# A change to a kernel

A Trainium2 kernel in raw Bass. Each change is traced through the code before it is run; then its result is given, and at the end why.

## The inputs

The reference program's inputs, by name, type and shape:

~~~text
L0_attn_x: float32 [4, 1024, 128]
L0_attn_Wq: float32 [128, 128]
L0_attn_bq: float32 [128]
L0_attn_Wk: float32 [128, 128]
L0_attn_bk: float32 [128]
L0_attn_Wv: float32 [128, 128]
L0_attn_bv: float32 [128]
L0_attn_Wo: float32 [128, 128]
L0_attn_bo: float32 [128]
L0_ffn_ew: float32 [6, 3]
L0_ffn_act_w: float32 [6]
L0_ffn_We: float32 [20, 128, 128]
L0_ffn_be: float32 [20, 128]
L0_ffn_Wq: float32 [6, 128, 128]
L0_ffn_Wk: float32 [6, 128, 128]
L0_ffn_Wv: float32 [6, 128, 128]
L0_ffn_Wo: float32 [6, 128, 128]
L0_ffn_ln_g: float32 [128]
L0_ffn_ln_b: float32 [128]
~~~

## The kernel

This version passes the check below. Parts that the changes do not touch are left out, as marked.

~~~python
from contextlib import ExitStack
import concourse.bass as bass
from concourse import mybir
F32 = mybir.dt.float32
BF16 = mybir.dt.bfloat16
ALU = mybir.AluOpType
ACT = mybir.ActivationFunctionType
AX = mybir.AxisListType
D = 128
B = 4
S = 1024
NODES = 6
MAX_PREV = 5
HEADS = 8
DH = 16
TERMS = 6
KR = TERMS * DH
KM = KR + 3
GROUP = 4
NB = S // 128
ATTN_STEPS = 2 * B
STEPS = ATTN_STEPS + NODES * B
SLOTS = 32
# ... lines 24 to 30 left out
def has_proj(g):
    return 0 <= g + 2 < STEPS
# ... lines 33 to 92 left out
G0 = -2
# ... lines 94 to 104 left out
def wait(eng, sem, v):
    if not isinstance(v, int) or v > 0:
        eng.wait_ge(sem, v)
LOOPS = [(1, 4), (9, 10)]
def iterations(eng, body, first=G0, last=STEPS):
    g = first
    while g <= last:
        loop = next((l for l in LOOPS if l[0] == g), None)
        if loop:
            with eng.Fori(0, loop[1]) as pair:
                body(g, pair)
                body(g + 1, pair)
            g += 2 * loop[1]
        else:
            body(g, None)
            g += 1
def edges():
    first = 0
# ... lines 123 to 128 left out
def preln_attention_cell(nc, x, Wq, bq, Wk, bk, Wv, bv, Wo, bo, ew, act_w, We, be, fWq, fWk, fWv, fWo, ln_g, ln_b, out):
    EDGES = edges()
    A_COLS = 3 * D + 3
    O_COLS = 2 * D + 1
    SETS = 2 + NODES
    def dram(name, shape, dt=F32):
        return nc.dram_tensor(name, shape, dt).ap()
    set_a = dram("set_a", [SETS, D, A_COLS])
    set_v = dram("set_v", [SETS, D, D])
    set_o = dram("set_o", [SETS, D, O_COLS])
    xt = dram("xt", [4 + 4 * NODES, D, S])
    resid = dram("resid", [2 * STEPS, D, S])
# ... lines 141 to 146 left out
    with ExitStack() as ctx:
# ... lines 148 to 153 left out
        k_aug = sb("k_aug", [128, 2, HEADS, S], BF16)
        q_aug = sb("q_aug", [128, 2, HEADS, S], BF16)
        probs = sb("probs", [128, PRING, GROUP, 512])
        v_sb = sb("v_sb", [128, 2, NB, HEADS, 32])
# ... lines 158 to 163 left out
        q1 = sb("q1", [128, S])
        k32 = sb("k32", [128, S])
        q32 = sb("q32", [128, S])
# ... lines 167 to 173 left out
        ctx_t = sb("ctx_t", [128, 2, 2, S])
        den = sb("den", [128, 2 * GROUP * S // 128])
        rden = sb("rden", [128, 2 * GROUP * S // 128])
        rden_b = sb("rden_b", [128, 2, S])
        res_sb = sb("res_sb", [128, S])
        node_t = sb("node_t", [128, S])
        xtok = sb("xtok", [128, NB, D])
        xhat = sb("xhat", [128, NB, D])
        stats = sb("stats", [128, NB, 6])
        mv = sb("mv", [128, NB, 2])
        var = sb("var", [128, NB])
        rest_t = sb("rest_t", [128, S])
        sd = sb("sd", [128, NB])
        rstd = sb("rstd", [128, NB])
        ident = sb("ident", [128, 128])
        identb = sb("identb", [128, 128], BF16)
        gain = sb("gain", [128, D])
        shift = sb("shift", [128, D])
        sc = psum("sc", [128, 3, 512])
        ring = psum("ring", [128, 2, 2, 512])
        acc = psum("acc", [128, 512])
# ... lines 195 to 207 stand in the diff
        ew_b = prep[:, 896:896 + 3 * NODES]
        aw_b = prep[:, 920:920 + NODES]
        be_c = prep[:, 928:928 + 20]
        be_rows = prep[0:20, 2688:2688 + D]
        bes = prep[:, 950:950 + 2 * NODES]
        vb = prep[:, 964:964 + NODES]
        bvo = prep[:, 972:974]
        bo_col = prep[:, 974:975]
# ... lines 216 to 222 stand in the diff
            mrow_dram mrow_loaded0 mrow_loaded1 parts_stored aug_loaded0 aug_loaded1
            den_stored den_loaded rden_done rden_stored rden_loaded ctx_done ctx_step q1_stored node_stored loaded x1_loaded
            tok_stored tok_step var_ready sd_done rstd_done xhat_done xt_stored final_step final_stored""".split()
        s = {n: sem(n) for n in names}
        ring_free = [s["ring_free0"], s["ring_free1"]]
# ... lines 228 to 230 left out
        def ring_use(g, use):
            at = ring_uses(g).index(use)
            return at, (TOTAL[g]["ring"] + at) % 2
        def claim(pe, g, pair, use):
            at, r = ring_use(g, use)
# ... lines 236 to 239 left out
            wait(pe, ring_free[r], v)
            return ring[:, r]
        def filled(eng, g, pair, use):
            at, r = ring_use(g, use)
            eng.wait_ge(s["ring_full"], value("ring", g, pair, at + 1))
            return ring[:, r], ring_free[r]
        def evacuated(eng, g, pair, use):
            at, r = ring_use(g, use)
            v = (TOTAL[g]["ring"] + at) // 2 + 1
            if pair is not None:
                v = v + (TOTAL[g + 2]["ring"] - TOTAL[g]["ring"]) // 2 * pair
            eng.wait_ge(ring_free[r], v)
            if eng.engine == mybir.EngineType.SP and pair is not None:
                eng.sem_inc(s["sp_tick"], 1)
        def evacuated_before(eng, g, pair):
            n = TOTAL[g]["ring"] - 1
            v = n // 2 + 1
            if pair is not None:
                v = v + (TOTAL[g + 2]["ring"] - TOTAL[g]["ring"]) // 2 * pair
# ... lines 259 to 317 stand in the diff
                    eng.sem_inc(s["sp_tick"], 1)
            def weight_set(step):
                if isinstance(step, int):
                    return step % 2 if step < ATTN_STEPS else 2 + (step - ATTN_STEPS) // B
                return (step - ATTN_STEPS) // B + 2
# ... lines 323 to 332 left out
            def loads_for(g, pair):
                if has_proj(g):
                    st = g + 2 if pair is None else pair * 2 + (g + 2)
                    sp.dma_start(xk[:, :], xt[source(st, "k")]).then_inc(s["loaded"], 16)
                    sp.dma_start(xq[:, :], xt[source(st, "q")]).then_inc(s["loaded"], 16)
                    sp.dma_start(w_a[:, :], set_a[weight_set(st)]).then_inc(s["loaded"], 16)
                if has_max(g):
                    st = g + 1 if pair is None else pair * 2 + (g + 1)
                    sp.dma_start(xv[:, :], xt[source(st, "v")]).then_inc(s["loaded"], 16)
                    sp.dma_start(w_v[:, :], set_v[weight_set(st)]).then_inc(s["loaded"], 16)
                if has_out(g):
                    st = g - 1 if pair is None else pair * 2 + (g - 1)
                    sp.dma_start(w_o[:, :], set_o[weight_set(st)]).then_inc(s["loaded"], 16)
                    at = st if g - 1 < ATTN_STEPS else st + STEPS
                    sp.dma_start(res_sb[:, :], resid[at]).then_inc(s["loaded"], 16)
            def aug_loads(g, hg):
                par = g % 2
                heads = slice(GROUP * hg, GROUP * hg + GROUP)
                src_k = parts_k[par][:, heads].rearrange("a h d t -> a d h t")
                src_q = parts_q[par][:, heads].rearrange("a h d t -> a d h t")
                for t, (pk, pq) in enumerate([(0, 0), (0, 1), (0, 2), (1, 0), (1, 1), (2, 0)]):
                    sp.dma_start(k_aug[DH * t:DH * t + DH, par, heads, :], src_k[pk]).then_inc(aug_loaded[hg], 16)
                    sp.dma_start(q_aug[DH * t:DH * t + DH, par, heads, :], src_q[pq]).then_inc(aug_loaded[hg], 16)
# ... lines 356 to 364 left out
            def body(g, pair):
                par = g % 2
# ... lines 367 to 379 left out
                if has_out(g):
# ... lines 381 to 383 left out
                    for j in range(GROUP):
                        src = rdens.rearrange("(g h) t -> h g t", g=2)[j:j + 1]
                        sp.dma_start(rden_b[32 * j:32 * j + 32, :, :], src.broadcast_to([32, 2, S])).then_inc(s["rden_loaded"], 16)
                if has_proj(g):
                    st = g + 2 if pair is None else pair * 2 + (g + 2)
                    evacuated(sp, g, pair, ("q1", 0))
                    sp.dma_start(resid[st + STEPS], q1[:, :]).then_inc(s["q1_stored"], 16)
                    hold(sp, s["k_split"], value("proj", g, pair, 1))
                    sp.dma_start(parts_k[par].rearrange("a h d t -> (h d) a t"), ksp[:, :, :]).then_inc(s["parts_stored"], 16)
                    hold(sp, s["q_split"], value("proj", g, pair, 1))
                    sp.dma_start(parts_q[par].rearrange("a h d t -> (h d) a t"), qsp[:, :, :]).then_inc(s["parts_stored"], 16)
                if has_out(g):
                    evacuated(sp, g, pair, ("out", 0))
                    st = g - 1 if pair is None else pair * 2 + (g - 1)
                    if tail(g) == "":
                        if g - 1 < ATTN_STEPS:
                            sp.dma_start(resid[st + 1], node_t[:, :]).then_inc(s["node_stored"], 16)
                        else:
                            sp.dma_start(xt[st], node_t[:, :]).then_inc(s["node_stored"], 16)
# ... lines 403 to 409 left out
                if tail(g):
                    b = (g - 1) // 2 if pair is None else pair + (g - 1) // 2
                    if tail(g) == "mid":
                        evacuated(sp, g, pair, ("t1", 0))
                        sp.dma_start(x1_tok[b], xtok[:, :, :]).then_inc(s["tok_stored"], 16)
                        evacuated(sp, g, pair, ("t2", 0))
                        sp.dma_start(xt[b + 4], rest2).then_inc(s["xt_stored"], 16)
# ... lines 417 to 422 stand in the diff
                        evacuated(sp, g, pair, ("q", 0))
                        hold(sp, s["q1_stored"], value("proj", g, pair, 16, 16))
                    if has_max(g):
                        evacuated(sp, g, pair, ("v", 0))
                    if has_out(g):
                        evacuated(sp, g, pair, ("out", 0))
                    if has_out(g) and tail(g) == "":
                        hold(sp, s["node_stored"], node_value(g, pair))
                    if tail(g) == "mid":
# ... lines 432 to 438 stand in the diff
            def node_value(g, pair):
                n = sum(1 for i in range(G0, g + 1) if has_out(i) and tail(i) == "")
                if pair is None:
                    return 16 * n
                per = sum(1 for i in (g + 1, g + 2) if has_out(i) and tail(i) == "")
                return 16 * n + 16 * per * pair
            rest2 = rest_t[:, :]
            res_tok = rest_t[:, :].rearrange("p (k d) -> p k d", k=NB)
            loads_for(G0, None)
            for g in range(G0, LOOPS[1][0]):
                body(g, None)
            iterations(sp, body, LOOPS[1][0])
            hold(sp, s["final_stored"], 16 * B)
            hold(sp, s["node_stored"], node_value(STEPS, None))
# ... lines 453 to 514 stand in the diff
                    last = pe.matmul(region[:, half, :], w, src[:, 512 * half:512 * half + 512], start=True, stop=True)
                last.then_inc(s["ring_full"], 1)
            def chore(g, pair, use):
                kind, hg = use
                if kind == "k":
# ... lines 520 to 550 left out
                else:
# ... lines 552 to 556 left out
                    for k in range(NB):
                        src = node_t[:, 128 * k:128 * k + 128] if kind == "t1" else xhat[:, k, :]
                        last = pe.transpose(region[:, k // 4, 128 * (k % 4):128 * (k % 4) + 128], src, ident[:, :])
                    last.then_inc(s["ring_full"], 1)
            def score(g, pair, n, j):
                i = 4 * n + j
                before = i - 2 if i >= 3 else (-1, 0, -2)[i]
                wait(pe, s["exp_done"], value("scores", g, pair, before))
                hg, qh, kc = n // 16, n // 8 % 2, n % 8
                h = GROUP * hg + j
                pe.matmul(sc[:, i % 3, :], k_aug[0:KM, g % 2, h, 128 * kc:128 * kc + 128],
                          q_aug[0:KM, g % 2, h, 512 * qh:512 * qh + 512], start=True, stop=True).then_inc(s["scores_ready"], 1)
            def max_scores(g, pair, u):
                hg, qb, h = u // 32, u % 32 // 4, u // 32 * GROUP + u % 4
                region = claim(pe, g, pair, ("max", u))
                par = (g + 1) % 2
# ... lines 573 to 576 left out
            def pv(g, pair, t):
                par, t_in = (g % 2, t) if t >= 0 else ((g - 1) % 2, t + SLOTS)
                hg, kc = t_in // 16, t_in % 8
                pe.wait_ge(s["exp_done"], value("scores", g, pair, 4 * (t + 1)))
                if kc == 0:
                    wait(pe, s["acc_free"], value("acc", g, pair, t_in // 8 + has_out(g)))
# ... lines 583 to 586 left out
            def body(g, pair):
                for n in range(SLOTS):
                    for use in chores(g, n):
                        chore(g, pair, use)
                    if has_max(g) and n % 16 == 0:
                        pe.wait_ge(aug_loaded[n // 16], aug_value(g, pair))
                    if has_b(g) and n % 16 == 0:
                        pe.wait_ge(mrow_loaded[n // 16], mrow_value(g, pair))
                    for half in range(2):
                        if has_b(g):
                            score(g, pair, n, 2 * half)
                            score(g, pair, n, 2 * half + 1)
                        if has_max(g):
                            max_scores(g, pair, 2 * n + half)
                    for t in pv_slots(g, n):
                        pv(g, pair, t)
            def aug_value(g, pair):
                v = 16 * 2 * TERMS * (g + 2)
# ... lines 605 to 618 stand in the diff
                    region, free = filled(act, g, pair, use)
                    wait(act, s["k_split"], value("proj", g, pair))
                    act.activation(k32[:, :], flat(region), ACT.Identity, bias=w_a[:, 3 * D + 2:3 * D + 3]).then_inc(free, 1)
                elif kind == "q1":
                    region, free = filled(act, g, pair, use)
                    if g > G0:
                        act.wait_ge(s["q1_stored"], value("proj", g, pair, 0, 16))
                    act.activation(q1[:, :], flat(region), ACT.Identity, bias=w_a[:, 3 * D:3 * D + 1]).then_inc(free, 1)
                elif kind == "q":
                    region, free = filled(act, g, pair, use)
                    wait(act, s["q_split"], value("proj", g, pair))
                    act.activation(q32[:, :], flat(region), ACT.Identity, bias=w_a[:, 3 * D + 1:3 * D + 2]).then_inc(free, 1)
                elif kind == "v":
# ... lines 632 to 634 left out
                    act.activation(v_sb[:, (g + 1) % 2].rearrange("p k h e -> p (k h) e")[:, :, 0:DH],
                                   flat(region).rearrange("p (a e) -> p a e", e=DH), ACT.Copy).then_inc(free, 1)
                elif kind == "mrow":
                    region, free = filled(act, g, pair, use)
                    wait(act, s["mrow_dram"], value("mrow", g, pair, (0 if hg else int(has_b(g))) * 16 - 16, 16))
                    act.activation(mrow_sb[:, hg, :], flat(region)[0:3 * GROUP, :], ACT.Copy).then_inc(free, 1)
                elif kind == "t2":
                    region, free = filled(act, g, pair, use)
                    act.activation(rest_t[:, :], flat(region), ACT.Copy).then_inc(free, 1)
            def body(g, pair):
                for n in range(SLOTS):
                    for use in chores(g, n):
                        chore(g, pair, use)
                    if n == AT_DEN and has_out(g):
                        context(g, pair, (g - 1) % 2, 3, 2, 0)
                    if n in (10, 18, 26) and has_b(g):
                        q = n // 8 - 1
                        context(g, pair, g % 2, q, 8 * (q + 1) + 2 * has_out(g), q + has_out(g))
                    if has_b(g):
                        if n >= PRING or has_out(g):
                            act.wait_ge(s["pv_done"], value("pv", g, pair, n - PRING + 1 + 2 * has_out(g)))
                        for j in range(GROUP):
                            i = 4 * n + j
                            act.wait_ge(s["scores_ready"], value("scores", g, pair, i + 1))
                            act.activation(probs[:, n % PRING, j, :], sc[:, i % 3, :], ACT.Exp).then_inc(s["exp_done"], 1)
                    if tail(g) and n == AT_T1 + 6:
                        act.wait_ge(s["var_ready"], value("tail", g, pair, B + 1))
                        act.activation(sd[:, :], var[:, :], ACT.Sqrt).then_inc(s["sd_done"], 1)
            def context(g, pair, par, q, pvs, nth):
# ... lines 664 to 670 stand in the diff
            pool.wait_ge(s["prep_id"], 1)
            pool.affine_select(out=ident[:, :], in_=ident[:, :], compare_op=ALU.not_equal, fill=1.0, base=0,
                               pattern=[[-1, 128]], channel_multiplier=1).then_inc(s["prep_id"], 1)
# ... lines 674 to 685 stand in the diff
                pool.wait_ge(step, first + 1)
                pool.tensor_tensor(tmp, src, parts[0], ALU.subtract).then_inc(step, 1)
                pool.wait_ge(step, first + 2)
                pool.sem_inc(s["pool_tick"], 1)
                pool.tensor_copy(parts[1], tmp).then_inc(step, 1)
                pool.wait_ge(step, first + 3)
                pool.tensor_tensor(parts[2], tmp, parts[1], ALU.subtract).then_inc(done, 1)
            def m_split(g, pair, hg, nth):
                if hg:
                    evacuated_before(pool, g, pair)
                else:
# ... lines 697 to 703 stand in the diff
                part = ctx_t[:, (g - 1) % 2, :, :]
                pool.tensor_tensor(part, part, rden_b[:, :, :], ALU.mult).then_inc(s["ctx_done"], 1)
            def body(g, pair):
                if has_b(g):
                    m_split(g, pair, 1, 0)
                if has_proj(g):
                    for use, src, parts, step, done in (("k", k32, ksp, "k_step", "k_split"), ("q", q32, qsp, "q_step", "q_split")):
                        evacuated(pool, g, pair, (use, 0))
                        if g > G0:
                            pool.wait_ge(s["parts_stored"], value("proj", g, pair, 0, 32))
                        if use == "q":
                            pool.wait_ge(s["k_split"], value("proj", g, pair, 1))
                            if has_out(g):
                                pool.wait_ge(s["ctx_done"], value("out", g, pair, 1))
                        split(src[:, :], [parts[:, a, :] for a in range(3)], rest[:, :], s[step],
                              value("proj", g, pair, 0, 3), s[done])
                        if use == "k" and has_out(g):
                            context(g, pair)
                elif has_out(g):
# ... lines 723 to 770 stand in the diff
                    for c, edge in enumerate(EDGES):
                        for w, dst in ((1, bes[:, 2 * c:2 * c + 1]), (2, bes[:, 2 * c + 1:2 * c + 2]),
                                       (0, st_a[:, 2 + c, 3 * D:3 * D + 1])):
                            e = edge[w]
                            last = dve.tensor_scalar(dst, out1[:, e:e + 1], ew_b[:, 3 * c + w:3 * c + w + 1], None, ALU.mult)
                elif kind == "wt":
                    for h in range(2):
                        src = out1[:, 64 * h:64 * h + 64].rearrange("p (a e) -> p a e", e=8)
                        if i == 2:
                            dst = st_v[:, h, :]
                        else:
                            dst = st_a[:, h, D * (1 + i):D * (2 + i)]
# ... lines 783 to 791 left out
                elif kind == "bo":
                    dve.wait_ge(s["prep_step"], 2)
# ... lines 794 to 800 left out
                elif kind == "wkk":
                    last = dve.tensor_copy(st_a[:, 2 + i, 2 * D:3 * D], out1)
                elif kind == "wvv":
                    last = dve.tensor_copy(st_v[:, 2 + i, :], out1)
                elif kind == "cols":
                    dve.tensor_copy(st_a[:, 2 + i, 3 * D + 2:3 * D + 3], out1[:, 0:1])
                    last = dve.tensor_copy(vb[:, i:i + 1], out1[:, 1:2])
# ... lines 808 to 819 stand in the diff
                    region, free = filled(dve, g, pair, ("t1", 0))
                    dve.tensor_copy(xtok[:, :, :].rearrange("p k d -> p (k d)"), flat(region)).then_inc(free, 1)
                elif 1 <= k0 <= 4:
                    if k0 == 1:
                        evacuated(dve, g, pair, ("t1", 0))
# ... lines 825 to 828 left out
                elif k0 == 5:
                    dve.wait_ge(s["tok_step"], value("tail", g, pair, 1, 2))
                    dve.sem_inc(s["dve_tick"], 1)
# ... lines 832 to 837 left out
                elif k0 == 8:
                    dve.wait_ge(s["sd_done"], value("tail", g, pair, B + 1))
                    dve.reciprocal(rstd[:, :], sd[:, :]).then_inc(s["rstd_done"], 1)
                    dve.wait_ge(s["rstd_done"], value("tail", g, pair, 1))
                    if tail(g) == "last":
                        wait(dve, s["final_stored"], value("last", g, pair, 0, 16))
# ... lines 844 to 846 left out
                elif k0 == 10 and tail(g) == "last":
                    dve.wait_ge(s["xhat_done"], value("tail", g, pair, 1))
                    dve.tensor_tensor(xhat[:, :, :], xhat[:, :, :], gain[:, :].rearrange("p (o d) -> p o d", o=1).broadcast_to([128, NB, D]),
                                      ALU.mult).then_inc(s["final_step"], 1)
# ... lines 851 to 857 left out
            def body(g, pair):
                for n in range(SLOTS):
                    if n == AT_OUT and has_out(g):
                        region, free = filled(dve, g, pair, ("out", 0))
                        dve.scalar_tensor_tensor(node_t[:, :], flat(region), w_o[:, 2 * D:2 * D + 1], res_sb[:, :],
                                                 ALU.mult, ALU.add).then_inc(free, 1)
                    if n == AT_RDEN and has_out(g):
                        dve.wait_ge(s["den_loaded"], value("out", g, pair, 16, 16))
                        dve.reciprocal(rden[:, :], den[:, :]).then_inc(s["rden_done"], 1)
                    if tail(g):
                        tail_part(g, pair, n)
                    if has_max(g):
                        for u in (2 * n, 2 * n + 1):
                            region, free = filled(dve, g, pair, ("max", u))
                            dve.tensor_reduce(mx[:, u // 32, u % 32 // 4, u % 4:u % 4 + 1], region, AX.XY, ALU.max).then_inc(free, 1)
# ... lines 873 to 890 left out
~~~

## The check

Each version is built for the chip and then run in the instruction-level simulator with its race detector on. The run must end, and the outputs must be finite and agree with the reference within bounds. A version can fail by a data race, a semaphore race, a deadlock, NaN or inf, wrong values, a read of memory that it has not written, or a refusal by the build. The simulator fills memory that was never written with NaN and refuses most reads of bytes that still belong to an earlier tile.

## Change 1, to the kernel above

~~~diff
--- before.py
+++ after.py
@@ -195,13 +195,14 @@
         raw = probs[:, :, :, :].rearrange("p a b c -> p (a b c)")[:, 0:(4 + 7 * NODES) * D].rearrange(
             "p (m d) -> p m d", d=D)
         prep = v_sb[:, :, :, :, :].rearrange("p a b c d -> p (a b c d)")
-        st_a = q_aug[:, 0, :, :].rearrange("p a b -> p (a b)").bitcast(F32)[:, 0:SETS * A_COLS].rearrange(
-            "p (s c) -> p s c", s=SETS)
-        st_v = q_aug[:, 1, 0:2, :].rearrange("p a b -> p (a b)").bitcast(F32).rearrange("p (s c) -> p s c", s=SETS)
-        st_o = q_aug[:, 1, 2:4, :].rearrange("p a b -> p (a b)").bitcast(F32)[:, 0:2 * O_COLS].rearrange(
-            "p (s c) -> p s c", s=2)
-        st_z = q_aug[:, 1, 4:8, :].rearrange("p a b -> p (a b)").bitcast(F32)[:, 0:NODES * O_COLS].rearrange(
-            "p (s c) -> p s c", s=NODES)
+        half_q = q_aug[:, 1, :, :].rearrange("p a b -> p (a b)").bitcast(F32)
+        half_k = k_aug[:, 1, :, :].rearrange("p a b -> p (a b)").bitcast(F32)
+        st_a = half_q[:, 0:SETS * A_COLS].rearrange("p (s c) -> p s c", s=SETS)
+        st_o = half_q[:, SETS * A_COLS:SETS * A_COLS + 2 * O_COLS].rearrange("p (s c) -> p s c", s=2)
+        st_v = half_k[:, 0:SETS * D].rearrange("p (s c) -> p s c", s=SETS)
+        st_z = half_k[:, SETS * D:SETS * D + NODES * O_COLS].rearrange("p (s c) -> p s c", s=NODES)
+        x_in = [ctx_t[:, b // 2, b % 2, :].rearrange("p (k d) -> p k d", k=NB) for b in range(B)]
+        x_out = [rden_b[:, 0, :], rden_b[:, 1, :], node_t[:, :], rest_t[:, :]]
         ones_col = prep[:, 2561:2562]
         wek_t, wev_t, wo_t = prep[:, 0:D], prep[:, D:2 * D], prep[:, 2 * D:3 * D]
         wo_c = prep[:, 3 * D:7 * D].rearrange("p (t j e) -> p t j e", t=4, j=4)
@@ -216,7 +217,7 @@
         rows = prep[0:1, 1024:1024 + NODES * D]
         brow = prep[0:1, 2048:2048 + 4 * D].rearrange("p (w h c) -> p w h c", w=2, h=2)
         one = prep[0:1, 2560:2561]
-        names = """prep_in prep_jobs prep_evac prep_made prep_stored prep_zero prep_ones prep_zeroed prep_cleared
+        names = """prep_in1 prep_in2 prep_x_stored prep_ln prep_jobs prep_evac prep_made prep_stored prep_zero prep_ones prep_zeroed prep_cleared
             prep_id prep_x prep_norm prep_step ones_set consts
             scores_ready exp_done pv_done acc_ready acc_free ring_full ring_free0 ring_free1
             k_split q_split m_split k_step q_step m_step pool_tick dve_tick sp_tick
@@ -259,59 +260,72 @@
             eng.wait_ge(ring_free[n % 2], v)
         def flat(region):
             return region.rearrange("p a b -> p (a b)")
-        JOBS = [("be", 0)] + [("wt", w) for w in range(3)] + [("bcol", 0), ("wo_t", 0), ("bo", 0)] + [("wo_c", t) for t in range(4)]
+        JOBS = [("wt", w) for w in range(3)] + [("bcol", 0), ("x_t", 0), ("xhat_t", 0)]
+        FIRST_JOBS = len(JOBS)
+        JOBS += [("x_t", 1), ("xhat_t", 1), ("wo_t", 0), ("bo", 0)] + [("wo_c", t) for t in range(4)] + [("be", 0)]
         JOBS += [(kind, c) for c in range(NODES) for kind in ("wek_t", "wev_t", "wkk", "wvv", "cols", "row")]
-        JOBS += [(kind, b) for b in range(B) for kind in ("x_t", "xhat_t")]
+        JOBS += [(kind, b) for b in (2, 3) for kind in ("x_t", "xhat_t")]
         job_at = {j: n for n, j in enumerate(JOBS)}
-        N_PREP_IN = 4 + 7 * NODES + 7 + 4
-        N_STORED = 2 * B + 3 + 3 * NODES
+        N_IN1 = 3 + 4
+        N_IN2 = 7 + 7 * NODES + 1
+        N_STORED1 = 4
+        N_STORED = 2 * B + 2 + 3 + 3 * NODES
         @block.sync
         def _(sp):
-            n_in = 0
-            def load(dst, src):
-                nonlocal n_in
-                sp.dma_start(dst, src).then_inc(s["prep_in"], 16)
-                n_in += 1
-            for n, w in enumerate((Wq, Wk, Wv, Wo)):
-                load(raw[:, n, :], w)
+            def load(dst, src, part):
+                sp.dma_start(dst, src).then_inc(s[f"prep_in{part}"], 16)
+            def x_store(b, what):
+                sp.wait_ge(s["prep_evac"], job_at[what, b] + 1)
+                dst, m = (resid[2 * b], 2 * b) if what == "x_t" else (xt[b], 2 * b + 1)
+                sp.dma_start(dst, x_out[m % 4]).then_inc(s["prep_x_stored"], 16)
+            for b in range(B):
+                sp.dma_start(x_in[b], x[b].rearrange("(k p) d -> p k d", p=128)).then_inc(s["prep_x"], 16)
+                if b == 0:
+                    for n, w in enumerate((Wq, Wk, Wv)):
+                        load(raw[:, n, :], w, 1)
+                    sp.wait_ge(s["prep_zero"], 1)
+                    for w, bias in enumerate((bq, bk)):
+                        for h in range(2):
+                            load(brow[:, w, h, :].rearrange("p (a e) -> p a e", e=DH)[:, :, 0:8],
+                                 bias[64 * h:64 * h + 64].rearrange("(o a e) -> o a e", o=1, e=8), 1)
+            load(raw[:, 3, :], Wo, 2)
+            load(be_rows, be, 2)
+            load(bvo[:, 0:1], bv.rearrange("(d o) -> d o", o=1), 2)
+            load(bvo[:, 1:2], bo.rearrange("(d o) -> d o", o=1), 2)
+            load(ew_b, ew.rearrange("(o c) w -> o (c w)", o=1).partition_broadcast(128), 2)
+            load(aw_b, act_w.rearrange("(o c) -> o c", o=1).partition_broadcast(128), 2)
+            load(gain[:, :], ln_g.rearrange("(o c) -> o c", o=1).partition_broadcast(128), 2)
+            load(shift[:, :], ln_b.rearrange("(o c) -> o c", o=1).partition_broadcast(128), 2)
             for c, (eq, ek, ev) in enumerate(EDGES):
                 for n, w in enumerate((We[eq], We[ek], We[ev], fWq[c], fWk[c], fWv[c], fWo[c])):
-                    load(raw[:, 4 + 7 * c + n, :], w)
-            sp.wait_ge(s["prep_zero"], 1)
-            load(be_rows, be)
-            load(bvo[:, 0:1], bv.rearrange("(d o) -> d o", o=1))
-            load(bvo[:, 1:2], bo.rearrange("(d o) -> d o", o=1))
-            load(ew_b, ew.rearrange("(o c) w -> o (c w)", o=1).partition_broadcast(128))
-            load(aw_b, act_w.rearrange("(o c) -> o c", o=1).partition_broadcast(128))
-            load(gain[:, :], ln_g.rearrange("(o c) -> o c", o=1).partition_broadcast(128))
-            load(shift[:, :], ln_b.rearrange("(o c) -> o c", o=1).partition_broadcast(128))
-            for w, bias in enumerate((bq, bk)):
-                for h in range(2):
-                    load(brow[:, w, h, :].rearrange("p (a e) -> p a e", e=DH)[:, :, 0:8],
-                         bias[64 * h:64 * h + 64].rearrange("(o a e) -> o a e", o=1, e=8))
-            assert n_in == N_PREP_IN
-            for b in range(B):
-                if b:
-                    sp.wait_ge(s["prep_evac"], job_at["x_t", b - 1] + 1)
-                    sp.wait_ge(s["prep_norm"], b)
-                sp.dma_start(xtok[:, :, :], x[b].rearrange("(k p) d -> p k d", p=128)).then_inc(s["prep_x"], 16)
-                sp.wait_ge(s["prep_evac"], job_at["x_t", b] + 1)
-                sp.dma_start(resid[2 * b], k32[:, :]).then_inc(s["prep_stored"], 16)
-                sp.wait_ge(s["prep_evac"], job_at["xhat_t", b] + 1)
-                sp.dma_start(xt[b], q32[:, :]).then_inc(s["prep_stored"], 16)
-            sp.wait_ge(s["prep_made"], 1)
-            sp.dma_start(set_a.rearrange("s p c -> p s c"), st_a).then_inc(s["prep_stored"], 16)
-            sp.dma_start(set_v.rearrange("s p c -> p s c"), st_v).then_inc(s["prep_stored"], 16)
-            sp.dma_start(set_o[0:2].rearrange("s p c -> p s c"), st_o).then_inc(s["prep_stored"], 16)
-            for c in range(NODES):
-                sp.dma_start(set_o[2 + c], st_z[:, c, :]).then_inc(s["prep_zeroed"], 16)
-            sp.wait_ge(s["prep_zeroed"], 16 * NODES)
-            for c in range(NODES):
-                for hg in range(2):
-                    sp.dma_start(set_o[2 + c, :, hg * D:hg * D + D].rearrange("(j e) o -> j e o", e=32)[:, 0:DH, :],
-                                 fWo[c][64 * hg:64 * hg + 64, :].rearrange("(j d) o -> j d o", j=4)).then_inc(s["prep_stored"], 16)
-                sp.dma_start(set_o[2 + c, DH:DH + 1, 0:D], rows[:, c * D:(c + 1) * D]).then_inc(s["prep_stored"], 16)
-            sp.wait_ge(s["prep_stored"], 16 * N_STORED)
+                    load(raw[:, 4 + 7 * c + n, :], w, 2)
+            x_store(0, "x_t")
+            x_store(0, "xhat_t")
+            for h in range(2):
+                sp.dma_start(set_a[h], st_a[:, h, :]).then_inc(s["prep_x_stored"], 16)
+            sp.wait_ge(s["prep_x_stored"], 16 * N_STORED1)
+            def second_part():
+                x_store(1, "x_t")
+                x_store(1, "xhat_t")
+                sp.wait_ge(s["prep_cleared"], 2)
+                for c in range(NODES):
+                    sp.wait_ge(s["prep_step"], 3)
+                    sp.dma_start(set_o[2 + c], st_z[:, c, :]).then_inc(s["prep_zeroed"], 16)
+                sp.wait_ge(s["prep_evac"], job_at["row", NODES - 1] + 1)
+                sp.dma_start(set_a[2:].rearrange("s p c -> p s c"), st_a[:, 2:, :]).then_inc(s["prep_stored"], 16)
+                sp.dma_start(set_v.rearrange("s p c -> p s c"), st_v).then_inc(s["prep_stored"], 16)
+                sp.dma_start(set_o[0:2].rearrange("s p c -> p s c"), st_o).then_inc(s["prep_stored"], 16)
+                sp.wait_ge(s["prep_zeroed"], 16 * NODES)
+                for c in range(NODES):
+                    for hg in range(2):
+                        sp.dma_start(set_o[2 + c, :, hg * D:hg * D + D].rearrange("(j e) o -> j e o", e=32)[:, 0:DH, :],
+                                     fWo[c][64 * hg:64 * hg + 64, :].rearrange("(j d) o -> j d o", j=4)).then_inc(s["prep_stored"], 16)
+                    sp.dma_start(set_o[2 + c, DH:DH + 1, 0:D], rows[:, c * D:(c + 1) * D]).then_inc(s["prep_stored"], 16)
+                for b in (2, 3):
+                    x_store(b, "x_t")
+                    x_store(b, "xhat_t")
+                sp.wait_ge(s["prep_stored"], 16 * (3 + 3 * NODES))
+                sp.wait_ge(s["prep_x_stored"], 16 * (N_STORED1 + 6))
             def hold(eng, sem_, v):
                 wait(eng, sem_, v)
                 if not isinstance(v, int):
@@ -417,6 +431,9 @@
                     else:
                         hold(sp, s["final_step"], value("last", g, pair, 3, 3))
                         sp.dma_start(out[(g - 1) % B].rearrange("(k p) d -> p k d", p=128), xhat[:, :, :]).then_inc(s["final_stored"], 16)
+                if g == G0:
+                    aug_loads(g, 1)
+                    second_part()
                 if g < STEPS:
                     n = g + 1
                     if has_proj(g):
@@ -432,7 +449,7 @@
                         hold(sp, s["xt_stored"], value("mid", g, pair, 16, 16))
                         hold(sp, s["tok_stored"], value("mid", g, pair, 16, 16))
                     loads_for(n, pair)
-                if has_proj(g):
+                if has_proj(g) and g > G0:
                     if has_b(g):
                         hold(sp, s["scores_ready"], value("scores", g, pair, 128))
                     aug_loads(g, 1)
@@ -453,62 +470,59 @@
             hold(sp, s["mrow_dram"], value("mrow", STEPS, None, 0, 16))
         @block.tensor
         def _(pe):
-            pe.wait_ge(s["prep_id"], 3)
-            pe.wait_ge(s["prep_in"], 16 * N_PREP_IN)
-            for n, (kind, i) in enumerate(JOBS):
-                region = ring[:, n % 2]
-                out1 = region[:, 0, 0:D]
-                after = n - 1
-                base = 4 + 7 * i
-                if kind == "be":
-                    last = pe.transpose(out1[:, 0:20], be_rows, ident[0:20, 0:20])
-                elif kind == "wt":
-                    wait(pe, s["prep_evac"], after)
-                    last = pe.transpose(out1, raw[:, i, :], ident[:, :])
-                elif kind == "bcol":
-                    wait(pe, s["prep_evac"], after)
-                    for w in range(2):
-                        for h in range(2):
-                            last = pe.matmul(region[:, 0, 2 * w + h:2 * w + h + 1], brow[:, w, h, :], one, start=True, stop=True)
-                elif kind == "wo_t":
-                    pe.wait_ge(s["prep_evac"], after)
-                    last = pe.transpose(out1, raw[:, 3, :], ident[:, :])
-                elif kind == "bo":
-                    pe.wait_ge(s["prep_evac"], n)
-                    last = pe.matmul(out1[:, 0:1], wo_t, bvo[:, 0:1], start=True, stop=True)
-                elif kind == "wo_c":
-                    pe.wait_ge(s["prep_evac"], after)
-                    pe.wait_ge(s["prep_step"], 2)
-                    last = pe.transpose(out1, wo_c[:, i].rearrange("p j e -> p (j e)"), ident[:, :])
-                elif kind in ("wek_t", "wev_t"):
-                    pe.wait_ge(s["prep_evac"], after)
-                    last = pe.transpose(out1, raw[:, base + (1 if kind == "wek_t" else 2), :], ident[:, :])
-                elif kind in ("wkk", "wvv"):
-                    pe.wait_ge(s["prep_evac"], n)
-                    w, at = (wek_t, 4) if kind == "wkk" else (wev_t, 5)
-                    last = pe.matmul(out1, w, raw[:, base + at, :], start=True, stop=True)
-                elif kind == "cols":
-                    pe.wait_ge(s["prep_evac"], after)
-                    pe.matmul(out1[:, 0:1], raw[:, base + 4, :], bes[:, 2 * i:2 * i + 1], start=True, stop=True)
-                    last = pe.matmul(out1[:, 1:2], raw[:, base + 5, :], bes[:, 2 * i + 1:2 * i + 2], start=True, stop=True)
-                elif kind == "row":
-                    pe.wait_ge(s["prep_evac"], n)
-                    last = pe.matmul(out1[0:1, :], vb[:, i:i + 1], raw[:, base + 6, :], start=True, stop=True)
-                else:
-                    if kind == "x_t":
-                        pe.wait_ge(s["prep_evac"], after)
-                        pe.wait_ge(s["prep_x"], 16 * (i + 1))
-                        src = xtok
+            def jobs(first, last_job):
+                for n in range(first, last_job):
+                    kind, i = JOBS[n]
+                    region = ring[:, n % 2]
+                    out1 = region[:, 0, 0:D]
+                    after = n - 1
+                    base = 4 + 7 * i
+                    if kind == "be":
+                        last = pe.transpose(out1[:, 0:20], be_rows, ident[0:20, 0:20])
+                    elif kind == "wt":
+                        wait(pe, s["prep_evac"], after)
+                        last = pe.transpose(out1, raw[:, i, :], ident[:, :])
+                    elif kind == "bcol":
+                        wait(pe, s["prep_evac"], after)
+                        for w in range(2):
+                            for h in range(2):
+                                last = pe.matmul(region[:, 0, 2 * w + h:2 * w + h + 1], brow[:, w, h, :], one, start=True, stop=True)
+                    elif kind == "wo_t":
+                        wait(pe, s["prep_evac"], after)
+                        last = pe.transpose(out1, raw[:, 3, :], ident[:, :])
+                    elif kind == "bo":
+                        pe.wait_ge(s["prep_evac"], n)
+                        last = pe.matmul(out1[:, 0:1], wo_t, bvo[:, 0:1], start=True, stop=True)
+                    elif kind == "wo_c":
+                        wait(pe, s["prep_evac"], after)
+                        pe.wait_ge(s["prep_step"], 2)
+                        last = pe.transpose(out1, wo_c[:, i].rearrange("p j e -> p (j e)"), ident[:, :])
+                    elif kind in ("wek_t", "wev_t"):
+                        wait(pe, s["prep_evac"], after)
+                        last = pe.transpose(out1, raw[:, base + (1 if kind == "wek_t" else 2), :], ident[:, :])
+                    elif kind in ("wkk", "wvv"):
+                        pe.wait_ge(s["prep_evac"], n)
+                        w, at = (wek_t, 4) if kind == "wkk" else (wev_t, 5)
+                        last = pe.matmul(out1, w, raw[:, base + at, :], start=True, stop=True)
+                    elif kind == "cols":
+                        wait(pe, s["prep_evac"], after)
+                        pe.matmul(out1[:, 0:1], raw[:, base + 4, :], bes[:, 2 * i:2 * i + 1], start=True, stop=True)
+                        last = pe.matmul(out1[:, 1:2], raw[:, base + 5, :], bes[:, 2 * i + 1:2 * i + 2], start=True, stop=True)
+                    elif kind == "row":
+                        pe.wait_ge(s["prep_evac"], n)
+                        last = pe.matmul(out1[0:1, :], vb[:, i:i + 1], raw[:, base + 6, :], start=True, stop=True)
                     else:
-                        pe.wait_ge(s["prep_evac"], after)
-                        pe.wait_ge(s["prep_norm"], i + 1)
-                        src = xhat
-                    for k in range(NB):
-                        last = pe.transpose(region[:, k // 4, 128 * (k % 4):128 * (k % 4) + 128], src[:, k, :], ident[:, :])
-                last.then_inc(s["prep_jobs"], 1)
-            pe.wait_ge(s["prep_evac"], len(JOBS))
-            pe.wait_ge(s["consts"], 1)
-            pe.wait_ge(s["ones_set"], 2)
+                        if kind == "x_t":
+                            wait(pe, s["prep_evac"], after)
+                            pe.wait_ge(s["prep_x"], 16 * (i + 1))
+                            src = x_in[i]
+                        else:
+                            wait(pe, s["prep_evac"], after)
+                            pe.wait_ge(s["prep_norm"], i + 1)
+                            src = xhat
+                        for k in range(NB):
+                            last = pe.transpose(region[:, k // 4, 128 * (k % 4):128 * (k % 4) + 128], src[:, k, :], ident[:, :])
+                    last.then_inc(s["prep_jobs"], 1)
             def project(g, pair, use, w, src, ready=None):
                 region = claim(pe, g, pair, use)
                 for half in range(2):
@@ -605,14 +619,25 @@
                 return v if pair is None else v + 16 * 2 * TERMS * 2 * pair
             def mrow_value(g, pair):
                 return 16 * (g + 1) if pair is None else pair * 32 + 16 * (g + 1)
-            iterations(pe, body)
+            pe.wait_ge(s["prep_id"], 3)
+            pe.wait_ge(s["prep_in1"], 16 * N_IN1)
+            pe.wait_ge(s["prep_step"], 1)
+            jobs(0, FIRST_JOBS)
+            pe.wait_ge(s["prep_evac"], FIRST_JOBS)
+            body(G0, None)
+            pe.wait_ge(s["prep_in2"], 16 * N_IN2)
+            evacuated(pe, G0, None, ("q1", 0))
+            evacuated(pe, G0, None, ("q", 0))
+            jobs(FIRST_JOBS, len(JOBS))
+            pe.wait_ge(s["prep_evac"], len(JOBS))
+            pe.wait_ge(s["consts"], 2)
+            pe.wait_ge(s["ones_set"], 2)
+            iterations(pe, body, G0 + 1)
         @block.scalar
         def _(act):
-            for b in range(B):
+            def deviation(b):
                 act.wait_ge(s["var_ready"], b + 1)
                 act.activation(sd[:, :], var[:, :], ACT.Sqrt).then_inc(s["sd_done"], 1)
-            act.wait_ge(s["prep_evac"], len(JOBS))
-            act.wait_ge(s["prep_stored"], 16 * N_STORED)
             def chore(g, pair, use):
                 kind, hg = use
                 if kind == "k":
@@ -664,7 +689,14 @@
                 act.wait_ge(s["pv_done"], value("pv", g, pair, pvs))
                 act.activation(ctx_t[:, par, q // 2, 512 * (q % 2):512 * (q % 2) + 512], acc[:, :],
                                ACT.Copy).then_inc(s["acc_free"], 1)
-            iterations(act, body)
+            deviation(0)
+            body(G0, None)
+            for b in range(1, B):
+                deviation(b)
+            act.wait_ge(s["prep_evac"], len(JOBS))
+            act.wait_ge(s["prep_stored"], 16 * (3 + 3 * NODES))
+            act.wait_ge(s["prep_x_stored"], 16 * (N_STORED1 + 6))
+            iterations(act, body, G0 + 1)
         @block.gpsimd
         def _(pool):
             pool.memset(ident[:, :], 0.0).then_inc(s["prep_id"], 1)
@@ -674,12 +706,8 @@
             pool.wait_ge(s["prep_id"], 2)
             pool.tensor_copy(identb[:, :], ident[:, :]).then_inc(s["prep_id"], 1)
             pool.wait_ge(s["prep_id"], 3)
-            pool.memset(k_aug[KR:KM, :, :, :], -1.0).then_inc(s["consts"], 1)
-            pool.wait_ge(s["prep_evac"], len(JOBS))
-            pool.wait_ge(s["prep_stored"], 16 * N_STORED)
-            for par in range(2):
-                pool.wait_ge(s["consts"], 1) if par == 0 else pool.wait_ge(s["ones_set"], 1)
-                pool.memset(v_sb[:, par].rearrange("p k h e -> p (k h) e")[:, :, DH:32], 1.0).then_inc(s["ones_set"], 1)
+            pool.memset(k_aug[KR:KM, 0, :, :], -1.0).then_inc(s["consts"], 1)
+            pool.wait_ge(s["consts"], 1)
             def split(src, parts, tmp, step, first, done):
                 pool.sem_inc(s["pool_tick"], 1)
                 pool.tensor_copy(parts[0], src).then_inc(step, 1)
@@ -697,7 +725,6 @@
                     evacuated(pool, g, pair, ("max", 31))
                 split(mx[:, hg], [msp[:, hg, :, a, :] for a in range(3)], mrest[:, hg], s["m_step"],
                       value("mrow", g, pair, 3 * nth, 3), s["m_split"])
-            pool.wait_ge(s["ones_set"], 2)
             def context(g, pair):
                 wait(pool, s["k_split"], value("proj", g, pair, int(has_proj(g))))
                 pool.wait_ge(s["rden_loaded"], value("out", g, pair, 16 * GROUP, 16 * GROUP))
@@ -723,48 +750,65 @@
                     context(g, pair)
                 if has_max(g):
                     m_split(g, pair, 0, int(has_b(g)))
-            iterations(pool, body)
+            body(G0, None)
+            pool.wait_ge(s["q_split"], 1)
+            pool.wait_ge(s["prep_evac"], len(JOBS))
+            pool.wait_ge(s["prep_stored"], 16 * (3 + 3 * NODES))
+            for par in range(2):
+                if par:
+                    pool.wait_ge(s["ones_set"], 1)
+                pool.memset(v_sb[:, par].rearrange("p k h e -> p (k h) e")[:, :, DH:32], 1.0).then_inc(s["ones_set"], 1)
+            pool.wait_ge(s["ones_set"], 2)
+            pool.memset(k_aug[KR:KM, 1, :, :], -1.0).then_inc(s["consts"], 1)
+            pool.wait_ge(s["consts"], 2)
+            iterations(pool, body, G0 + 1)
         @block.vector
         def _(dve):
             dve.memset(prep[:, :], 0.0).then_inc(s["prep_zero"], 1)
-            dve.memset(q_aug[:, :, :, :].rearrange("p a b c -> p (a b c)").bitcast(F32), 0.0).then_inc(s["prep_cleared"], 1)
+            dve.memset(st_a[:, :, :], 0.0).then_inc(s["prep_cleared"], 1)
+            dve.memset(half_k[:, 0:SETS * D + NODES * O_COLS], 0.0).then_inc(s["prep_cleared"], 1)
             dve.wait_ge(s["prep_zero"], 1)
-            dve.wait_ge(s["prep_cleared"], 1)
+            dve.wait_ge(s["prep_cleared"], 2)
             dve.memset(prep[:, 2560:2562], 1.0).then_inc(s["prep_step"], 1)
             dve.wait_ge(s["prep_id"], 2)
-            dve.wait_ge(s["prep_in"], 16 * N_PREP_IN)
-            dve.wait_ge(s["prep_step"], 1)
             for h in range(2):
                 dve.tensor_copy(st_a[:, h, 0:D], ident[:, :])
-                dve.tensor_copy(st_o[:, h, 2 * D:], ones_col)
-            for c, (eq, ek, ev) in enumerate(EDGES):
-                base = 4 + 7 * c
-                dve.tensor_scalar(st_a[:, 2 + c, 0:D], raw[:, base, :], ew_b[:, 3 * c:3 * c + 1], None, ALU.mult)
-                dve.tensor_copy(st_z[:, c, 2 * D:], aw_b[:, c:c + 1])
-                dve.tensor_scalar(st_a[:, 2 + c, D:2 * D], raw[:, base + 3, :], DH ** -0.5, None, ALU.mult)
-            for t in range(4):
-                last = dve.tensor_copy(wo_c[:, t, :, 0:8], raw[:, 3, 32 * t:32 * t + 32].rearrange("p (j e) -> p j e", e=8))
-            last.then_inc(s["prep_step"], 1)
+            def second_operands():
+                dve.wait_ge(s["prep_in2"], 16 * N_IN2)
+                dve.wait_ge(s["prep_step"], 1)
+                for h in range(2):
+                    dve.tensor_copy(st_o[:, h, 2 * D:], ones_col)
+                for t in range(4):
+                    last = dve.tensor_copy(wo_c[:, t, :, 0:8], raw[:, 3, 32 * t:32 * t + 32].rearrange("p (j e) -> p j e", e=8))
+                last.then_inc(s["prep_step"], 1)
+                for c in range(NODES):
+                    base = 4 + 7 * c
+                    dve.tensor_scalar(st_a[:, 2 + c, 0:D], raw[:, base, :], ew_b[:, 3 * c:3 * c + 1], None, ALU.mult)
+                    dve.tensor_scalar(st_a[:, 2 + c, D:2 * D], raw[:, base + 3, :], DH ** -0.5, None, ALU.mult)
+                    last = dve.tensor_copy(st_z[:, c, 2 * D:], aw_b[:, c:c + 1])
+                last.then_inc(s["prep_step"], 1)
             factor = 8 ** -0.5
             for n, (kind, i) in enumerate(JOBS):
                 region = ring[:, n % 2]
                 out1 = region[:, 0, 0:D]
+                if n == FIRST_JOBS:
+                    second_operands()
                 if kind == "x_t":
                     dve.wait_ge(s["prep_x"], 16 * (i + 1))
                     for k in range(NB):
-                        last = dve.bn_stats(stats[:, k, :], xtok[:, k, :])
-                    last.then_inc(s["prep_step"], 1)
-                    dve.wait_ge(s["prep_step"], 3 + 3 * i)
+                        last = dve.bn_stats(stats[:, k, :], x_in[i][:, k, :])
+                    last.then_inc(s["prep_ln"], 1)
+                    dve.wait_ge(s["prep_ln"], 1 + 3 * i)
                     for k in range(NB):
                         last = dve.bn_aggr(mv[:, k, :], stats[:, k, :])
-                    last.then_inc(s["prep_step"], 1)
-                    dve.wait_ge(s["prep_step"], 4 + 3 * i)
+                    last.then_inc(s["prep_ln"], 1)
+                    dve.wait_ge(s["prep_ln"], 2 + 3 * i)
                     dve.tensor_scalar(var[:, :], mv[:, :, 1], 1e-5, None, ALU.add).then_inc(s["var_ready"], 1)
                     dve.wait_ge(s["sd_done"], i + 1)
-                    dve.reciprocal(rstd[:, :], sd[:, :]).then_inc(s["prep_step"], 1)
-                    dve.wait_ge(s["prep_step"], 5 + 3 * i)
+                    dve.reciprocal(rstd[:, :], sd[:, :]).then_inc(s["prep_ln"], 1)
+                    dve.wait_ge(s["prep_ln"], 3 + 3 * i)
                     for k in range(NB):
-                        last = dve.tensor_scalar(xhat[:, k, :], xtok[:, k, :], mv[:, k, 0:1], rstd[:, k:k + 1], ALU.subtract, ALU.mult)
+                        last = dve.tensor_scalar(xhat[:, k, :], x_in[i][:, k, :], mv[:, k, 0:1], rstd[:, k:k + 1], ALU.subtract, ALU.mult)
                     last.then_inc(s["prep_norm"], 1)
                 dve.wait_ge(s["prep_jobs"], n + 1)
                 if kind == "be":
@@ -808,12 +852,12 @@
                 elif kind == "row":
                     last = dve.tensor_copy(rows[:, i * D:(i + 1) * D], out1[0:1, :])
                 elif kind == "x_t":
-                    wait(dve, s["prep_stored"], 32 * i)
-                    last = dve.tensor_copy(k32[:, :], flat(region))
+                    if i >= 2:
+                        dve.wait_ge(s["prep_x_stored"], 16 * (N_STORED1 + 2 * (i - 2)))
+                    last = dve.tensor_copy(x_out[2 * i % 4], flat(region))
                 else:
-                    last = dve.tensor_copy(q32[:, :], flat(region))
+                    last = dve.tensor_copy(x_out[(2 * i + 1) % 4], flat(region))
                 last.then_inc(s["prep_evac"], 1)
-            dve.sem_inc(s["prep_made"], 1)
             def tail_part(g, pair, n):
                 k0 = n - AT_T1
                 if k0 == 0:
~~~

### Trace

1. Diff, in order.
- Staging views: `st_a`, `st_o` in `q_aug[:, 1]`; `st_v`, `st_z` in `k_aug[:, 1]`; `x_in` in `ctx_t`; `x_out` is two halves of `rden_b`, then `node_t` and `rest_t`.
- Names: `prep_in` becomes `prep_in1`/`prep_in2`; `prep_x_stored` and `prep_ln` are new.
- Job list reordered, with `FIRST_JOBS`; the SP preamble is rewritten with `second_part`, called in the `g == G0` body.
- `aug_loads(g, 1)` at G0 moves ahead of `second_part`.
- PE: `jobs(first, last_job)` around `body(G0, None)`.
- ACT: `deviation(0)`, then body G0, then the other deviations.
- Pool: ones and -1 memsets split around body G0.
- DVE: narrower clears, `second_operands`, `prep_ln` counts, new wait for x evacuations.

2. Space of the views. `q_aug[:, 1]` is 8 x 1024 bf16 = 16384 bytes = 4096 fp32. `st_a` takes 8 x 387 = 3096 and `st_o` 2 x 257 = 514, in all 3610. `k_aug[:, 1]` also has 4096: 1024 + 6 x 257 = 2566. `x_in[b]` is 1024 fp32 = 8 x 128. All fit.

3. Do the staged bytes meet body G0? There par = 0, so `aug_loads` writes index 0 of `k_aug` and `q_aug`; staging sits in index 1. The Pool memset `k_aug[KR:KM, 1]` waits for `prep_stored` 16 x 21, which covers the `set_v` store, and SP has itself waited for `prep_zeroed` 96 before issuing the last of those. Closed.

4. Is `st_o` written before its store now that its clear is gone? `second_operands` writes column 2D of both sets. The `wo_c` evacuations write the rest, but those lines are left out; four 128-wide results for 2 x 256 columns match the size. Open, no fault shown.

5. Job counts. First part: three `wt`, `bcol`, `x_t 0`, `xhat_t 0`, so FIRST_JOBS = 6. Then 2 + 1 + 1 + 4 + 1 = 9, then 36, then 4: 55 jobs. N_IN1 = 3 weights + 4 bias pieces = 7. N_IN2 = Wo, be, two vectors, ew, act_w, gain and shift (8) + 42 = 50; `7 + 7 * NODES + 1` = 50. `prep_stored` gets 3 + 18 = 21. All agree.

6. Ring around G0. PE waits `prep_evac` 6, so both slots are empty. Body G0 claims three regions, slots 0, 1, 0. Then `evacuated` for `q1` and `q` precedes job 6. With the order k, q1, q these cover slot 1 and the second use of slot 0. The printed ACT branches have that order; `chores` is left out. Job 6 waits for `prep_evac` 5, job 7 for 6. No fault visible.

7. Deadlock? SP waits `prep_evac` 5 and 6; DVE reaches them after `sd_done` 1, which `deviation(0)` gives before ACT's body. Then SP stores, waits for 64, and loads step 0. PE, ACT and Pool run G0; SP waits only for those three. Inside `second_part` SP waits for `x_t 1`, which needs `sd_done` 2 for DVE to go on, given after ACT's body G0, whose `q` needs nothing from `second_part`. No cycle.

8. `prep_ln` for i: incremented at stats, aggregate, reciprocal; waits 1 + 3i, 2 + 3i, 3 + 3i. For i = 0: 1, 2, 3; for i = 3: 10, 11, 12. `prep_step`: 1 after the ones, 2 after `wo_c`, 3 after the node operands. Good.

9. `prep_x`. The old loop had, before load b, waits for `prep_evac` of `x_t` b-1 and for `prep_norm` b, so one load was in flight. Both waits left. SP now runs `sp.dma_start(x_in[b], ...).then_inc(s["prep_x"], 16)` for b = 0..3. Between b = 0 and b = 1 stand seven loads and `sp.wait_ge(s["prep_zero"], 1)`; between 1, 2 and 3 nothing. Is there anything that makes load 0 complete before load 1 starts? `prep_zero` comes from a DVE memset and says nothing of a load.

10. The readers: DVE `dve.wait_ge(s["prep_x"], 16 * (i + 1))` and PE the same. For i = 0 the value is 16, and up to four loads contribute, 64 in all. Per the DMA page of the Trainium skill, each transfer's 16 comes in separate +1s from engines that finish independently, and a threshold over two transfers in flight on one semaphore can pass before the earlier one has landed. Taken alone, 15 from load 0 and 1 from load 1 would meet the first wait while a part of `x_in[0]` is unwritten. For i = 1 the value 32, taken alone, could mix loads 1, 2, 3. Only i = 3, value 64, is a full total. Could issuing from one queue close it? The same page says completion is not FIFO per issuing engine. It is left as a suspicion that different increments might meet the wait.

11. `prep_x_stored`. For i = 2 DVE waits for 64; SP itself waits for 64 before issuing more, so that is a full total. For i = 3 it waits for 96, meant for the two stores of b = 1 from `x_out[2]` and `x_out[3]`. SP then does `x_store(2, "x_t")` after `prep_evac` of `x_t 2`, without having waited for 96; DVE's own i = 3 wait comes later than that evacuation. So, unless another SP wait in between covers b = 1's stores, b = 2's two stores can add to the same semaphore before those are complete. The SP waits in between are on `prep_cleared`, `prep_step`, `prep_evac` and `prep_zeroed`. A second suspicion of the same kind, later in the run.

12. The other new semaphores. `prep_in1` and `prep_in2` are each waited for at the full 7 and 50 transfers, so mixing does no harm. `prep_cleared` is two DVE increments, waited for at 2. `consts` is waited for at 1 before the second memset issues, then 2. These close.

13. Overwrites by later jobs. `xhat` for i = 1 is written after job `xhat_t 0` was evacuated, hence after PE's read. `x_out` 2 and 3 are first written by i = 1 and are not touched by G0, which has no tail, output or context work; Pool's scratch is `rest`, a different name from `rest_t`, its definition left out. No new hazard.

14. Weighing: allocation, counts and progress hold on the printed lines. The earliest suspected fault is the first wait on `prep_x` at 16 with more than one load in flight. A data race on `x_in[0]` would be its consequence, and might be reported instead; the `prep_x_stored` 96 wait would follow later. The forecast is a semaphore race, with some chance that the tool takes same-queue loads as ordered.

Verdict before the run: it fails with a semaphore race (chance of passing: 14 in 100).

### Result

The version failed with a data race.

~~~text
PsumBankConflict: PSUM bank conflict (core 0): PE WRITE(ring) and the earlier DVE READ(ring) both use PSUM bank 3, partitions 0-31, and nothing orders them: the earlier instruction is DVE instruction #101 and engine PE is only synchronized with DVE instructions through #100.
Prior Instruction I-13144 : DVE TensorCopy wait:S[prep_jobs]>=13 out=[dt.float32@q_aug_set+7449:[[8192, 128], [1, 128]]] in=[dt.float32@ring_set:[[2048, 128], [1, 128]]]  update:S[prep_evac]++1
Current Instruction I-1618 :  PE Matmult out=[dt.float32@ring_set:[[2048, 128], [1, 20]]] in=[dt.float32@ident_set:[[128, 20], [1, 20]], dt.float32@v_sb_set+2688:[[4096, 20], [1, 128]]] start_tensor_calc=True stop_tensor_calc=True is_transpose=True tile_size=(32, 128) tile_position=(0, 0)  update:S[prep_jobs]++1
~~~

## Trying a fix

The bank conflict names a PE transpose with 20 output columns, `be`, and the earlier DVE read guarded by `prep_jobs` >= 13. That read evacuates job 12, `("wo_c", 2)`; `be` is now job 14, and both use `ring[:, 0]`. Job 13 waited only for `prep_evac` 12, which covers jobs 0 to 11. The reordered JOBS list set this off: the `be` branch needed no wait as job 0. It must wait for `after`, 13; every other branch already waits. Waiting in that branch leaves the new order intact. Steps 10 and 11 raise separate counts: `prep_x` 16, 32 and 48 over four loads, and `prep_x_stored` 96 against b = 2's stores. The patch also gives each load a semaphore of its own and adds an SP wait before those stores.

~~~diff
--- before.py
+++ after.py
@@ -219,5 +219,5 @@
         one = prep[0:1, 2560:2561]
         names = """prep_in1 prep_in2 prep_x_stored prep_ln prep_jobs prep_evac prep_made prep_stored prep_zero prep_ones prep_zeroed prep_cleared
-            prep_id prep_x prep_norm prep_step ones_set consts
+            prep_id prep_x0 prep_x1 prep_x2 prep_x3 prep_norm prep_step ones_set consts
             scores_ready exp_done pv_done acc_ready acc_free ring_full ring_free0 ring_free1
             k_split q_split m_split k_step q_step m_step pool_tick dve_tick sp_tick
@@ -280,5 +280,5 @@
                 sp.dma_start(dst, x_out[m % 4]).then_inc(s["prep_x_stored"], 16)
             for b in range(B):
-                sp.dma_start(x_in[b], x[b].rearrange("(k p) d -> p k d", p=128)).then_inc(s["prep_x"], 16)
+                sp.dma_start(x_in[b], x[b].rearrange("(k p) d -> p k d", p=128)).then_inc(s[f"prep_x{b}"], 16)
                 if b == 0:
                     for n, w in enumerate((Wq, Wk, Wv)):
@@ -322,4 +322,5 @@
                                      fWo[c][64 * hg:64 * hg + 64, :].rearrange("(j d) o -> j d o", j=4)).then_inc(s["prep_stored"], 16)
                     sp.dma_start(set_o[2 + c, DH:DH + 1, 0:D], rows[:, c * D:(c + 1) * D]).then_inc(s["prep_stored"], 16)
+                sp.wait_ge(s["prep_x_stored"], 16 * (N_STORED1 + 2))
                 for b in (2, 3):
                     x_store(b, "x_t")
@@ -479,4 +480,5 @@
                     base = 4 + 7 * i
                     if kind == "be":
+                        wait(pe, s["prep_evac"], after)
                         last = pe.transpose(out1[:, 0:20], be_rows, ident[0:20, 0:20])
                     elif kind == "wt":
@@ -515,5 +517,5 @@
                         if kind == "x_t":
                             wait(pe, s["prep_evac"], after)
-                            pe.wait_ge(s["prep_x"], 16 * (i + 1))
+                            pe.wait_ge(s[f"prep_x{i}"], 16)
                             src = x_in[i]
                         else:
@@ -795,5 +797,5 @@
                     second_operands()
                 if kind == "x_t":
-                    dve.wait_ge(s["prep_x"], 16 * (i + 1))
+                    dve.wait_ge(s[f"prep_x{i}"], 16)
                     for k in range(NB):
                         last = dve.bn_stats(stats[:, k, :], x_in[i][:, k, :])
~~~

PE now writes job 14 only after `prep_evac` 13, so job 12's read is over. DVE needs nothing from job 14 to reach 13, so no cycle arises. Each `prep_x` count is a full transfer, and the SP wait for 96 covers six stores already issued. The three added semaphores should fit. The remaining risk is a later conflict around body G0 or in left-out lines, which the early stop hid. Chance of passing: 77 in 100.

The patched version passed the check.

The pass confirms that the `be` wait cures the reported conflict. The `prep_x` and `prep_x_stored` hunks were not tested alone, so no run shows that the check needed them. The patched version was not run on a chip.

## Why change 1 failed

The Trainium skill's PSUM page gives the rule: a TensorE write and a VectorE read of one bank and quadrant must not overlap. The chip does not arbitrate. An overlap raises an error and spoils data, and an early write can also replace job 12's result, so a run on a chip could end with an error or wrong values. Before the change the branch was safe with nothing in the ring ahead of it.

The trace in hindsight. Step 6 went wrong. It tested the ring only at the seam, "Job 6 waits for `prep_evac` 5, job 7 for 6. No fault visible", and did not test the later jobs. Step 5 had already counted `be` into the second part. Reading the PE branches one by one, each at its new index, shows the one that goes straight to `pe.transpose`. Step 13 also ended wrongly with "No new hazard." Its heading is overwrites by later jobs, but it looked only at SBUF buffers and not at the ring slot that job 14 overwrites.

Steps 9 to 11 quote the `prep_x` and `prep_x_stored` waits correctly, but the forecast took them for what the checker would report. The reported DVE instruction evacuates job 12, so the `prep_x` waits for 16 and 32 were already behind it and had drawn no report. By the Trainium skill's DMA page, an intermediate count over several transfers in flight does not by itself show that the earlier one landed.

To carry over. When jobs that share a two-slot PSUM ring are reordered, check for each job kind, at its new index, that PE has waited, in that branch or earlier, for the evacuation of job n - 2. A branch that was first in the old order may have no wait at all.
